# A change to a kernel

A Trainium2 kernel in raw Bass. Each change is traced through the code before it is run; then its result is given, and at the end why.

## The inputs

From the reference program:

~~~python
kernel_name = 'mk_decoder_postln_d2_seqx_r4_89a94b'
~~~

The reference program's inputs, by name, type and shape:

~~~text
x: float32 [8, 256, 512]
ctx_2048: float32 [8, 256, 512]
L0_attn_w_qkv: float32 [1536, 512]
L0_attn_w_out: float32 [512, 512]
L0_xattn_Wq: float32 [512, 512]
L0_xattn_bq: float32 [512]
L0_xattn_Wkv: float32 [512, 1024]
L0_xattn_bkv: float32 [1024]
L0_xattn_Wp: float32 [512, 512]
L0_xattn_bp: float32 [512]
L0_ffn_W0: float32 [2048, 512]
L0_ffn_bias0: float32 [2048]
L0_ffn_W1: float32 [512, 2048]
L0_ffn_bias1: float32 [512]
L1_attn_W_in: float32 [512, 1024]
L1_attn_conv_w: float32 [512, 512, 4]
L1_attn_conv_b: float32 [512]
L1_attn_W_x: float32 [512, 160]
L1_attn_W_dt: float32 [128, 512]
L1_attn_b_dt: float32 [512]
L1_attn_A_log: float32 [512, 16]
L1_attn_D: float32 [512]
L1_attn_W_out: float32 [512, 512]
L1_xattn_Wq: float32 [512, 512]
L1_xattn_Wg: float32 [512, 512]
L1_xattn_bg: float32 [512]
L1_xattn_Wkv: float32 [1024, 512]
L1_xattn_Wo: float32 [512, 512]
L1_ffn_gate: float32 [8, 512]
L1_ffn_expert_bias: float32 [8]
L1_ffn_w1: float32 [8, 256, 512]
L1_ffn_w2: float32 [8, 512, 256]
L1_ffn_w3: float32 [8, 256, 512]
L1_ffn_shared_w1: float32 [256, 512]
L1_ffn_shared_w2: float32 [512, 256]
L1_ffn_shared_w3: float32 [256, 512]
~~~

## The kernel

This version passes the check below. Parts that the changes do not touch are left out, as marked.

~~~python
from contextlib import ExitStack
import concourse.bass as bass
from concourse import mybir
F32 = mybir.dt.float32
F16 = mybir.dt.float16
BF16 = mybir.dt.bfloat16
I16 = mybir.dt.int16
ALU = mybir.AluOpType
ACT = mybir.ActivationFunctionType
AX = mybir.AxisListType
P = 128
B, S, D = 8, 256, 512
T = B * S
TT = T // P
TB = S // P
KD = D // P
H, HD = 16, 32
HQ = P // HD
EPS = 1e-5
SCALE = 1.0 / float(HD) ** 0.5
# ... lines 21 to 23 left out
ONE = 1
class Chain:
    def __init__(self, eng, sem, per=0, turn=0):
        self.eng, self.sem, self.per, self.turn, self.n = eng, sem, per, turn, 0
    def __call__(self, ins):
        self.n += 1
        ins.then_inc(self.sem, 1)
        self.eng.wait_ge(self.sem, ONE + self.turn * self.per + self.n)
    def end(self):
        assert self.n == self.per, (self.n, self.per)
def normalise(v, chain, y, out, ln, n):
    for t in range(TB):
        ins = v.bn_stats(ln.stats[:, t, :], y[:, t, :])
    chain(ins)
    v.sem_inc(ln.stats_seen, 1)
    for t in range(TB):
        ins = v.bn_aggr(ln.moments[:, t, :], ln.stats[:, t, :])
# ... lines 41 to 44 left out
        ins = v.tensor_scalar(out[:, t, :], y[:, t, :], ln.moments[:, t, 0:1], ln.rstd[:, t:t + 1],
                              ALU.subtract, ALU.mult)
# ... lines 47 to 63 left out
def spread(row, n):
    return row.rearrange("p (o d) -> p o d", o=1).to_broadcast([P, n, row.shape[-1]])
def each(col, n):
    return col.rearrange("p (h o) -> p h o", o=1).to_broadcast([P, col.shape[-1], n])
def transpose_tokens(pe, dst, src, ident):
    for t in range(TB):
        for c in range(KD):
            ins = pe.transpose(dst[:, c, t * P:(t + 1) * P], src[:, t, c * P:(c + 1) * P], ident[:, :])
    return ins
def to_features(pe, dst, w, at, xT, tiles=KD):
    for m in range(tiles):
        for c in range(KD):
            ins = pe.matmul(dst[:, m, :], w[:, c, at + m * P:at + (m + 1) * P], xT[:, c, :],
                            start=(c == 0), stop=(c == KD - 1))
    return ins
def to_tokens(pe, dst, xT, w, at=0, width=D, tiles=KD, first=True, last=True):
    for t in range(TB):
        for c in range(tiles):
            ins = pe.matmul(dst[:, t, :], xT[:, c, t * P:(t + 1) * P], w[:, c, at:at + width],
                            start=(first and c == 0), stop=(last and c == tiles - 1))
# ... lines 84 to 86 left out
def inverse_roots(g, ln):
    g.memset(ln.minus_half[:, :], -0.5).then_inc(ln.half_set, 1)
    g.wait_ge(ln.half_set, ONE + 1)
    with g.Fori(0, B) as n:
        inverse_root(g, ln, n)
def stream(sp, load, store):
    load(0, 0)
    with sp.Fori(0, B // 2 - 1) as pair:
# ... lines 95 to 101 left out
class Phase:
# ... lines 103 to 118 left out
    def sb(self, name, shape, dt=F32):
        return self.stack.enter_context(self.nc.sbuf_tensor(f"{self.name}_{name}", shape, dt))
    def ps(self, name, shape, dt=F32):
        return self.stack.enter_context(self.nc.psum_tensor(f"{self.name}_{name}", shape, dt))
    def sem(self, name, start=ONE):
        self.sems.append(self.stack.enter_context(self.nc.semaphore(f"{self.name}_{name}")))
        if start:
            self.nc.gpsimd.sem_inc(self.sems[-1], start)
# ... lines 127 to 136 left out
def self_attention(nc, A, x_in, x_out):
    with Phase(nc, "sa") as p:
# ... lines 139 to 148 left out
        prob = [p.sb(f"prob{s}", [P, HQ, 3, P]) for s in (0, 1)]
        probT = [p.sb(f"probT{s}", [P, HQ, P]) for s in range(3)]
        top = p.sb("top", [P, HQ, 2])
        neg = [p.sb(f"neg{s}", [P, HQ, 2]) for s in (0, 1)]
        total = p.sb("total", [P, TB, H])
        inv = p.sb("inv", [P, TB, H])
# ... lines 155 to 160 left out
        sc = p.ps("sc", [P, 3, D])
        tp = p.ps("tp", [P, HQ, P])
# ... lines 163 to 197 left out
        def _(pe):
            pe.wait_ge(consts, ONE + 32)
            pe.wait_ge(w_loaded, ONE + 16)
            with pe.Fori(0, B // 2) as pair:
                for s in (0, 1):
# ... lines 203 to 213 left out
                    for i, (at, ps_ready) in enumerate(((0, q_ps), (D, k_ps))):
                        dst = wide[1 - i][:, :, :].rearrange("p t (a s) -> p (t a) s", s=S)
                        for m in range(KD):
                            for c in range(KD):
                                ins = pe.matmul(dst[:, m, :], w_qkv[:, c, at + m * P:at + (m + 1) * P],
# ... lines 219 to 226 left out
                    def scores(r):
                        pe.wait_ge(sc_read, ONE + n * HQ + r)
                        rows = slice(r * HD, (r + 1) * HD)
                        for j in range(HQ):
                            pe.matmul(sc[:, 0, j * P:(j + 1) * P], q[rows, j, 0:P], k[rows, j, 0:P],
                                      start=True, stop=True, tile_position=(r * HD, 0))
                        for j in range(HQ):
                            ins = pe.matmul(sc[:, 1 + j // 2, (j % 2) * S:(j % 2 + 1) * S], q[rows, j, P:S],
                                            k[rows, j, :], start=True, stop=True, tile_position=(r * HD, 0))
                        ins.then_inc(sc_ps, 1)
                    def values(r):
                        pe.wait_ge(prob_ready, ONE + n * HQ + r + 1)
                        for part in range(3):
                            g = (n * HQ + r) * 3 + part
                            pe.wait_ge(tp_sb, ONE + g)
                            for j in range(HQ):
                                ins = pe.transpose(tp[:, j, :], prob[r % 2][:, j, part, :], ident[:, :])
                            ins.then_inc(tp_ps, 1)
                        pe.wait_ge(tp_sb, ONE + (n * HQ + r) * 3 + 3)
                        for j in range(HQ):
                            h = j * HQ + r
                            cols = slice(h * HD, (h + 1) * HD)
                            pe.matmul(wide[0][:, 0, cols], probT[0][:, j, :], val[:, 0, cols], start=True, stop=True)
                            pe.matmul(wide[0][:, 1, cols], probT[1][:, j, :], val[:, 0, cols], start=True, stop=False)
                            ins = pe.matmul(wide[0][:, 1, cols], probT[2][:, j, :], val[:, 1, cols], start=False, stop=True)
                        ins.then_inc(o_ps, 1)
# ... lines 253 to 255 left out
                    for r in range(HQ):
                        if r + 1 < HQ:
                            scores(r + 1)
                        values(r)
# ... lines 260 to 273 left out
        def _(act):
            with act.Fori(0, B // 2) as pair:
                for s in (0, 1):
# ... lines 277 to 291 left out
                    for r in range(HQ):
# ... lines 293 to 297 left out
                        for j in range(HQ):
                            h = j * HQ + r
                            act.activation(prob[r % 2][:, j, 0, :], masked[:, j, 0, :], ACT.Exp, scale=SCALE,
                                           bias=neg[r % 2][:, j, 0:1], accum_out=total[:, 0, h:h + 1])
                            ins = act.activation(prob[r % 2][:, j, 1:3, :].rearrange("p a b -> p (a b)"),
                                                 masked[:, j, 1:3, :].rearrange("p a b -> p (a b)"), ACT.Exp,
                                                 scale=SCALE, bias=neg[r % 2][:, j, 1:2],
                                                 accum_out=total[:, 1, h:h + 1])
# ... lines 306 to 310 left out
        def _(v):
            v.wait_ge(consts, ONE + 32)
            with v.Fori(0, B // 2) as pair:
                for s in (0, 1):
                    n = pair * 2 + s
                    chain = Chain(v, chain_v, 2 * HQ + 2 + 2, n)
                    def soften(r):
                        v.wait_ge(sc_ps, ONE + n * HQ + r + 1)
                        v.wait_ge(prob_ready, ONE + n * HQ + r)
                        v.tensor_tensor(masked[:, :, 0, :], sc[:, 0, :].rearrange("p (j c) -> p j c", c=P),
                                        mask[:, 0:1, :].to_broadcast([P, HQ, P]), ALU.add)
                        chain(v.tensor_tensor(masked[:, :, 1:3, :].rearrange("p j a c -> p j (a c)"),
                                              sc[:, 1:3, :].rearrange("p b (j c) -> p (b j) c", c=S),
                                              mask[:, 1:3, :].rearrange("p (o a) c -> p o (a c)", o=1)
                                              .to_broadcast([P, HQ, S]), ALU.add))
                        v.sem_inc(sc_read, 1)
                        v.tensor_reduce(top[:, :, 0], masked[:, :, 0, :], AX.X, ALU.max)
                        chain(v.tensor_reduce(top[:, :, 1], masked[:, :, 1:3, :].rearrange("p j a c -> p j (a c)"),
                                              AX.X, ALU.max))
                        v.tensor_scalar(neg[r % 2][:, :, :], top[:, :, :], -SCALE, None, ALU.mult)\
                            .then_inc(neg_ready, 1)
                    def copies(r):
                        for part in range(3):
                            v.wait_ge(tp_ps, ONE + (n * HQ + r) * 3 + part + 1)
                            v.wait_ge(o_ps, ONE + n * HQ + r)
                            v.tensor_copy(probT[part][:, :, :], tp[:, :, :]).then_inc(tp_sb, 1)
# ... lines 337 to 341 left out
                    chain(v.reciprocal(inv[:, :, :], total[:, :, :]))
                    v.wait_ge(o_ps, ONE + (n + 1) * HQ)
                    v.wait_ge(oT_ps, ONE + n)
                    v.tensor_tensor(o[:, :, :].rearrange("p t (h d) -> p (t h) d", d=HD),
                                    wide[0][:, :, :].rearrange("p t (h d) -> p (t h) d", d=HD),
                                    inv[:, :, :].rearrange("p t (h o) -> p (t h) o", o=1)
                                    .to_broadcast([P, TB * H, HD]), ALU.mult).then_inc(o_sb, 1)
                    v.wait_ge(y_ps, ONE + n + 1)
                    chain(v.tensor_tensor(y[:, :, :], wide[1][:, :, :], x[s][:, :, :], ALU.add))
                    v.sem_inc(x_free[s], 1)
# ... lines 352 to 354 left out
def quantise_rows(v, chain, ps, bias, raw, peak, scale, inverse, factor):
    heads = lambda a: a.rearrange("p t (h d) -> p (t h) d", d=HD)
    chain(v.tensor_tensor(raw[:, :, :], ps[:, :, :], bias.rearrange("p (o d) -> p o d", o=1).to_broadcast([P, TB, D]),
                          ALU.add))
    chain(v.tensor_reduce(peak[:, :], heads(raw[:, :, :]), AX.X, ALU.max, apply_absolute_value=True))
    chain(v.tensor_scalar(scale[:, :], peak[:, :], factor / 127.0, 1e-8, ALU.mult, ALU.max))
    chain(v.reciprocal(inverse[:, :], scale[:, :]))
    if factor != 1.0:
        chain(v.tensor_scalar(inverse[:, :], inverse[:, :], factor, None, ALU.mult))
    chain(v.tensor_tensor(heads(raw[:, :, :]), heads(raw[:, :, :]),
                          inverse[:, :].rearrange("p (h o) -> p h o", o=1).to_broadcast([P, TB * H, HD]), ALU.mult))
def cross_projections(nc, A, x_in, keep):
    with Phase(nc, "xp") as p:
# ... lines 368 to 376 left out
        peak = p.sb("peak", [P, TB * H])
        scale = [p.sb(f"scale{i}", [P, TB * H]) for i in (0, 1)]
        inverse = p.sb("inverse", [P, TB * H])
# ... lines 380 to 382 left out
        k_split = [p.sb(f"k_split{s}", [P, TB, H, 3, HD], BF16) for s in (0, 1)]
        vT = p.sb("vT", [P, KD, T])
        vT_int = p.sb("vT_int", [P, KD, T], BF16)
# ... lines 386 to 402 left out
        def _(sp):
            sp.dma_start(keep.ident[:, :], A["ident"]).then_inc(consts, 16)
# ... lines 405 to 416 left out
            def keep_k(pair, s):
                n = pair * 2 + s
                sp.wait_ge(k_split_ready, ONE + n + 1)
                sp.dma_start(keep.k_hat[:, bass.ds(n * TB, TB), :, :, :].rearrange("p t h a d -> p (t h a d)"),
# ... lines 421 to 425 left out
        def _(pe):
            pe.wait_ge(consts, ONE + 64)
            with pe.Fori(0, B // 2) as pair:
                for s in (0, 1):
# ... lines 430 to 432 left out
                    for t in range(TB):
                        for c in range(KD):
                            ins = pe.transpose(wide[0][:, :, :].rearrange("p t (a s) -> p (t a) s", s=S)[:, c, t * P:(t + 1) * P],
                                               x[s][:, t, c * P:(c + 1) * P], keep.ident[:, :])
# ... lines 437 to 460 left out
            for i in range(TT // TB):
                if i >= 2:
                    pe.wait_ge(vt_read, ONE + i - 1)
                for t in range(TB):
                    for m in range(KD):
                        at = (i * TB + t) * P
                        ins = pe.transpose(vt_ps[i % 2][:, t, m * P:(m + 1) * P], vT_int[:, m, at:at + P],
                                           keep.ident_b[:, :])
                ins.then_inc(vt_ready, 1)
        @block.scalar
        def _(act):
            act.wait_ge(consts, ONE + 64)
            act.activation(keep.ident_b[:, :], keep.ident[:, :], ACT.Copy).then_inc(keep.ident_b_ready, 1)
            with act.Fori(0, B) as n:
# ... lines 475 to 478 left out
            for i in range(TT // TB):
                act.wait_ge(vt_ready, ONE + i + 1)
                act.activation(keep.v_int[:, i * TB:(i + 1) * TB, :].rearrange("p t d -> p (t d)"),
# ... lines 482 to 484 left out
        def _(v):
            v.wait_ge(consts, ONE + 64)
            with v.Fori(0, B // 2) as pair:
                for s in (0, 1):
# ... lines 489 to 493 left out
                    quantise_rows(v, chain, wide[2], b_k[:, :], raw, peak, scale[0], inverse, 1.0)
                    v.sem_inc(k_raw, 1)
# ... lines 496 to 498 left out
                    v.wait_ge(q_ps, ONE + n + 1)
                    quantise_rows(v, chain, wide[1], b_q[:, :], raw, peak, scale[1], inverse, SCALE)
                    v.sem_inc(q_raw, 1)
                    v.tensor_scalar(keep.q_int[:, bass.ds(n * TB, TB), :], raw[:, :, :], ROUND, ROUND,
                                    ALU.add, ALU.subtract)
                    chain(v.tensor_scalar(keep.q_scale[:, bass.ds(n * TB, TB), :],
                                          scale[1][:, :].rearrange("p (t h) -> p t h", h=H), 1.0, None, ALU.mult))
                    v.wait_ge(v_ps, ONE + n + 1)
                    for m in range(KD):
                        ins = v.tensor_scalar(vT[:, m:m + 1, bass.ds(n * S, S)],
                                              wide[0][:, :, :].rearrange("p t (a s) -> p (t a) s", s=S)[:, m:m + 1, :],
                                              b_v[:, m:m + 1], None, ALU.add)
                    ins.then_inc(v_sb, 1)
                    v.wait_ge(v_sb, ONE + n + 1)
                    chain.end()
            end = Chain(v, tail)
            end(v.tensor_reduce(v_peak[:, :], vT[:, :, :], AX.X, ALU.max, apply_absolute_value=True))
            end(v.tensor_scalar(keep.v_scale[:, :], v_peak[:, :], 1.0 / 127.0, 1e-8, ALU.mult, ALU.max))
            end(v.reciprocal(v_inv[:, :], keep.v_scale[:, :]))
            for m in range(KD):
                ins = v.tensor_scalar(vT[:, m, :], vT[:, m, :], v_inv[:, m:m + 1], ROUND, ALU.mult, ALU.add)
            end(ins)
            v.tensor_scalar(vT_int[:, :, :], vT[:, :, :], ROUND, None, ALU.subtract).then_inc(v_int_ready, 1)
        @block.gpsimd
        def _(g):
            with g.Fori(0, B // 2) as pair:
                for s in (0, 1):
                    n = pair * 2 + s
                    chain = Chain(g, chain_g, 5, n)
                    part = lambda i: k_split[s][:, :, :, i, :].rearrange("p t h d -> p (t h) d")
                    heads = lambda a: a[:, :, :].rearrange("p t (h d) -> p (t h) d", d=HD)
                    g.wait_ge(k_int_ready, ONE + n + 1)
                    chain(g.tensor_tensor(heads(k_val), heads(k_int), scale[0][:, :].rearrange("p (h o) -> p h o", o=1)
                                          .to_broadcast([P, TB * H, HD]), ALU.mult))
                    g.wait_ge(k_kept[s], ONE + pair * 16)
                    g.sem_inc(waited, 1)
                    chain(g.tensor_scalar(part(0), heads(k_val), 1.0, None, ALU.mult))
                    chain(g.tensor_tensor(heads(k_rest), heads(k_val), part(0), ALU.subtract))
                    g.sem_inc(waited, 1)
                    chain(g.tensor_scalar(part(1), heads(k_rest), 1.0, None, ALU.mult))
                    chain(g.tensor_tensor(part(2), heads(k_rest), part(1), ALU.subtract))
                    g.sem_inc(k_split_ready, 1)
                    chain.end()
KEYS = 1024
SLOTS = 3
GROUP = 8
GROUPS = TT // GROUP
PREPS = 2 * TT // GROUP
EVERY = TT // PREPS
USES = TT * GROUPS + PREPS
class Transposes:
    def __init__(self):
        self.order = []
        for t in range(TT):
            self.order += [(t, 0)] + ([(None, t // EVERY)] if t % EVERY == 0 else []) + [(t, 1)]
        self.by = {}
        for u, (t, g) in enumerate(self.order):
            self.by[u] = "a" if t is not None and g == 1 else "v"
        self.count = {e: sum(x == e for x in self.by.values()) for e in "av"}
    def use(self, t, g):
        return self.order.index((t, g))
    def copied(self, eng, sems, h, u):
        e = self.by[u % USES]
        eng.wait_ge(sems[e], ONE + h * self.count[e] + sum(self.by[i] == e for i in range(u + 1)))
def cross_heads(nc, keep):
    tr = Transposes()
# ... lines 565 to 581 stand in the diff
        tp = p.ps("tp", [P, GROUP * P], BF16)
        o = p.ps("o", [P, TT, HD])
        scores_ready = p.sem("scores_ready"); bias_ready = p.sem("bias_ready"); exp_done = p.sem("exp_done")
        tp_ready = p.sem("tp_ready")
        copied = {"a": p.sem("copied_by_scalar"), "v": p.sem("copied_by_vector")}
        tile_done = p.sem("tile_done"); o_read = p.sem("o_read")
        rep_ready = p.sem("rep_ready"); head_ready = p.sem("head_ready"); chain_v = p.sem("chain_v"); chain_o = p.sem("chain_o")
# ... lines 589 to 615 stand in the diff
                    b = (g * GROUP + j) % TT
# ... lines 617 to 687 stand in the diff
                eng.wait_ge(copied[tr.by[u]], ONE + h * tr.count[tr.by[u]] + sum(tr.by[i] == tr.by[u] for i in range(u + 1)))
                eng.sem_inc(head_ready, 1)
                return
            if t >= 2:
                eng.wait_ge(tile_done, ONE + h * TT + t - 1)
            else:
                eng.wait_ge(tile_done, ONE + h * TT)
            tr_out(probT[t % 2][:, g * GROUP:(g + 1) * GROUP, :].rearrange("p b q -> p (b q)"),
                   tp[:, :].bitcast(I16)).then_inc(copied[tr.by[u]], 1)
# ... lines 697 to 720 stand in the diff
            for g in range(PREPS):
                v.wait_ge(tp_ready, ONE + g + 1)
                dst = (qT if g < PREPS // 2 else kT)[0]
                at = (g * GROUP * P) % T
                copy(dst[:, at:at + GROUP * P], tp[0:3 * HD, :]).then_inc(head_ready, 1)
            def finish(h, s):
                chain = Chain(v, chain_o, 2, h)
                v.wait_ge(tile_done, ONE + (h + 1) * TT)
                chain(v.tensor_tensor(both[:, :], total[s][:, 0, :], total[s][:, 1, :], ALU.add))
                chain(v.reciprocal(inv[:, :], both[:, :]))
                v.tensor_tensor(keep.o[:, :, bass.ds(h * HD, HD)], o[:, :, :],
# ... lines 732 to 768 stand in the diff
                for a in range(3):
                    g.tensor_copy(q_rep[:, :, a, :], keep.q_int[:, :, bass.ds(h * HD, HD)])
                g.tensor_copy(k_rep[:, :, :, :].rearrange("p t a d -> p t (a d)"),
                              keep.k_hat[:, :, bass.ds(h, 1), :, :].rearrange("p t h a d -> p t (h a d)"))\
                    .then_inc(rep_ready, 1)
# ... lines 774 to 791 stand in the diff
        b = p.sb("b", [P, D])
        x = [p.sb(f"x{s}", [P, TB, D]) for s in (0, 1)]
        o = [p.sb(f"o{s}", [P, TB, D]) for s in (0, 1)]
        xb = p.sb("xb", [P, TB, D])
        oT = p.sb("oT", [P, KD, S])
        y = p.sb("y", [P, TB, D])
        y_out = [p.sb(f"y_out{s}", [P, TB, D]) for s in (0, 1)]
        ln = Norm(p)
        oT_psum = [p.ps(f"oT_psum{s}", [P, KD, S]) for s in (0, 1)]
        y_psum = [p.ps(f"y_psum{s}", [P, TB, D]) for s in (0, 1)]
        w_loaded = p.sem("w_loaded")
        x_loaded = [p.sem(f"x_loaded{s}") for s in (0, 1)]
        o_loaded = [p.sem(f"o_loaded{s}") for s in (0, 1)]
        stored = [p.sem(f"stored{s}") for s in (0, 1)]
        oT_ps = p.sem("oT_ps"); oT_sb = p.sem("oT_sb"); y_ps = p.sem("y_ps"); y_read = p.sem("y_read")
        xb_ready = p.sem("xb_ready"); y_done = p.sem("y_done"); chain_v = p.sem("chain_v")
        block = p.block()
        @block.sync
        def _(sp):
            sp.dma_start(w[:, :, :], tiled(A["L0_xattn_Wp"])).then_inc(w_loaded, 16)
            sp.dma_start(b[:, :], over_partitions(A["L0_xattn_bp"], D)).then_inc(w_loaded, 16)
            def load(pair, s):
                n = pair * 2 + s
                sp.wait_ge(oT_ps, ONE + pair * 2)
                sp.dma_start(o[s][:, :, :].rearrange("p t d -> p (t d)"),
                             keep.o[:, bass.ds(n * TB, TB), :].rearrange("p t d -> p (t d)")).then_inc(o_loaded[s], 16)
                sp.wait_ge(xb_ready, ONE + pair * 2)
                sp.dma_start(x[s][:, :, :], tokens(x_in, n)).then_inc(x_loaded[s], 16)
            def store(pair, s):
                sp.wait_ge(y_done, ONE + pair * 2 + s + 1)
                sp.dma_start(tokens(x_out, pair * 2 + s), y_out[s][:, :, :]).then_inc(stored[s], 16)
            stream(sp, load, store)
            for s in (0, 1):
                sp.wait_ge(stored[s], ONE + 16 * (B // 2))
        @block.gpsimd
        def _(g):
            g.memset(ln.minus_half[:, :], -0.5).then_inc(ln.half_set, 1)
            g.wait_ge(ln.half_set, ONE + 1)
            g.wait_ge(w_loaded, ONE + 32)
            with g.Fori(0, B // 2) as pair:
                for s in (0, 1):
                    n = pair * 2 + s
                    g.wait_ge(x_loaded[s], ONE + pair * 16 + 16)
                    g.wait_ge(y_read, ONE + n)
                    g.tensor_tensor(xb[:, :, :], x[s][:, :, :],
# ... lines 837 to 840 left out
        def _(pe):
            pe.wait_ge(w_loaded, ONE + 32)
            def transposes(s, n, pair):
                pe.wait_ge(o_loaded[s], ONE + pair * 16 + 16)
                pe.wait_ge(oT_sb, ONE + pair * 2)
                for t in range(TB):
                    for c in range(KD):
                        ins = pe.transpose(oT_psum[s][:, c, t * P:(t + 1) * P], o[s][:, t, c * P:(c + 1) * P],
                                           keep.ident[:, :])
                ins.then_inc(oT_ps, 1)
            with pe.Fori(0, B // 2) as pair:
# ... lines 852 to 862 left out
        def _(act):
            with act.Fori(0, B // 2) as pair:
                for s in (0, 1):
# ... lines 866 to 868 left out
                    for m in range(KD):
                        ins = act.activation(oT[:, m, :], oT_psum[s][:, m, :], ACT.Copy, scale=keep.v_scale[:, m:m + 1])
                    ins.then_inc(oT_sb, 1)
        @block.vector
        def _(v):
            with v.Fori(0, B // 2) as pair:
                for s in (0, 1):
# ... lines 876 to 881 left out
                    v.sem_inc(y_read, 1)
# ... lines 883 to 885 left out
def cross_attention(nc, A, x_in, x_out):
    with Phase(nc, "xa") as keep:
        keep.ident = keep.sb("ident", [P, P])
        keep.ident_b = keep.sb("ident_b", [P, P], BF16)
        keep.q_int = keep.sb("q_int", [P, TT, D], BF16)
        keep.k_hat = keep.sb("k_hat", [P, TT, H, 3, HD], BF16)
        keep.v_int = keep.sb("v_int", [P, TT, D], BF16)
        keep.q_scale = keep.sb("q_scale", [P, TT, H])
        keep.v_scale = keep.sb("v_scale", [P, KD])
        keep.ident_b_ready = keep.sem("ident_b_ready")
        cross_projections(nc, A, x_in, keep)
        keep.o = keep.sb("o", [P, TT, D])
        cross_heads(nc, keep)
        cross_output(nc, A, x_in, x_out, keep)
def gelu_ffn(nc, A, x_in, x_out):
# ... lines 901 to 903 left out
    with Phase(nc, "gf") as p:
# ... lines 905 to 960 left out
        def _(pe):
            pe.wait_ge(consts, ONE + 48)
            with pe.Fori(0, B // 2) as pair:
                for s in (0, 1):
# ... lines 965 to 969 left out
                    for m in range(KF):
                        if m % 2 == 0 and m // 2 >= 3:
                            pe.wait_ge(hid_sb, ONE + n * HALVES + m // 2 - 2)
                        elif m % 2 == 0:
# ... lines 974 to 991 left out
        def _(act):
# ... lines 993 to 997 left out
            with act.Fori(0, B // 2) as pair:
                for s in (0, 1):
# ... lines 1000 to 1003 left out
                    for m in range(KF):
                        if m % 2 == 0:
                            act.wait_ge(hid_ps, ONE + n * HALVES + m // 2 + 1)
                        ins = act.activation(hid[s][:, m, :], hid_psum[m // 2 % 3][:, m % 2, :], ACT.Gelu,
                                             bias=b0[:, m:m + 1])
# ... lines 1009 to 1011 left out
        def _(v):
# ... lines 1013 to 1019 left out
            with v.Fori(0, B // 2) as pair:
                for s in (0, 1):
# ... lines 1022 to 1025 left out
                    v.sem_inc(y_read, 1)
                    chain(v.tensor_tensor(y[:, :, :], x[s][:, :, :], e[:, :, :], ALU.add))
                    v.sem_inc(x_free[s], 1)
# ... lines 1029 to 1031 left out
def state_space(nc, A, x_in, x_out):
# ... lines 1033 to 1036 left out
    with Phase(nc, "ss") as p:
# ... lines 1038 to 1114 left out
        def _(pe):
# ... lines 1116 to 1118 left out
            with pe.Fori(0, B // 2) as pair:
# ... lines 1120 to 1162 left out
        def _(act):
            act.wait_ge(consts, ONE + 80)
            act.activation(flat(a[:, :, :]), flat(a[:, :, :]), ACT.Exp).then_inc(a_ready, 1)
            act.wait_ge(a_ready, ONE + 2)
            act.wait_ge(padded, ONE + 1)
            with act.Fori(0, B) as n:
# ... lines 1169 to 1182 left out
                act.activation(flat(soft[:, :, :]), flat(soft[:, :, :]), ACT.Exp, scale=-1.0).then_inc(exp_z, 1)
                act.wait_ge(exp_z, ONE + n + 1)
                act.activation(flat(soft[:, :, :]), flat(soft[:, :, :]), ACT.Ln, bias=1.0).then_inc(soft_ready, 1)
                act.wait_ge(delta_ready, ONE + n + 1)
                for m in range(KD):
                    act.wait_ge(scanned, ONE + n * KD + m)
                    for i in range(N):
                        ins = act.activation(decay[:, i, 1:], delta[:, m, 1:], ACT.Exp, scale=a[:, m, i:i + 1])
                    ins.then_inc(decay_ready, 1)
        @block.gpsimd
        def _(g):
            g.memset(ln.minus_half[:, :], -0.5).then_inc(ln.half_set, 1)
            g.wait_ge(ln.half_set, ONE + 1)
            with g.Fori(0, B // 2) as pair:
# ... lines 1197 to 1206 left out
        def _(v):
# ... lines 1208 to 1212 left out
            with v.Fori(0, B // 2) as pair:
                for s in (0, 1):
# ... lines 1215 to 1236 left out
                    for m in range(KD):
# ... lines 1238 to 1244 left out
                        chain(v.tensor_reduce(soft[:, m, :], state[:, :, :].rearrange("p n t -> p t n"), AX.X, ALU.add))
# ... lines 1246 to 1250 left out
                    v.sem_inc(x_free[s], 1)
# ... lines 1252 to 1254 left out
def linear_attention(nc, A, x_in, x_out):
    SMALL = 1e-6
    with Phase(nc, "la") as p:
# ... lines 1258 to 1276 left out
        z = p.sb("z", [P, TB * H])
# ... lines 1278 to 1323 left out
        def _(pe):
            pe.wait_ge(consts, ONE + 64)
            pe.wait_ge(ones_set, ONE + 1)
            with pe.Fori(0, B // 2) as pair:
                for s in (0, 1):
# ... lines 1329 to 1334 left out
                    to_tokens(pe, w[1], cT[s], w_kv, at=D).then_inc(v_ps, 1)
# ... lines 1336 to 1370 left out
        def _(act):
            act.preload_act_table_set("exp_and_others")
            with act.Fori(0, B) as n:
                act.wait_ge(low_ready, ONE + n * 2 + 1)
                act.activation(low[:, :], low[:, :], ACT.Exp).then_inc(low_exp, 1)
# ... lines 1376 to 1380 left out
                act.activation(low[:, :], low[:, :], ACT.Exp).then_inc(low_exp, 1)
                act.wait_ge(g_raw, ONE + n + 1)
                act.activation(flat(g[:, :, :]), flat(g[:, :, :]), ACT.Tanh, scale=0.5).then_inc(g_sb, 1)
# ... lines 1384 to 1386 left out
        def _(v):
            v.memset(ones[:, :], 1.0).then_inc(ones_set, 1)
            v.wait_ge(consts, ONE + 64)
            with v.Fori(0, B // 2) as pair:
                for s in (0, 1):
                    n = pair * 2 + s
                    chain = Chain(v, chain_v, 3 + 3, n)
                    def feature_map(i, ps_ready, src, dst, ready):
# ... lines 1395 to 1397 left out
                        v.scalar_tensor_tensor(flat(dst[:, :, :]), flat(src[:, :, :]), 0.0, low[:, :],
# ... lines 1399 to 1408 left out
                    chain(v.tensor_scalar(z[:, :].rearrange("p (t h) -> p t h", t=TB), kv_psum[:, 0:TB, 0:H], SMALL, 2.0,
# ... lines 1410 to 1412 left out
                    v.tensor_tensor(o[:, :, :].rearrange("p t (h d) -> p (t h) d", d=HD),
                                    w[2][:, :, :].rearrange("p t (h d) -> p (t h) d", d=HD), each(z[:, :], HD), ALU.mult)\
# ... lines 1415 to 1422 left out
                    v.sem_inc(x_free[s], 1)
# ... lines 1424 to 1426 left out
def experts(nc, A, x_in, x_out):
    E = 8
    HID = 256
    KH = HID // P
    with Phase(nc, "ex") as p:
# ... lines 1432 to 1438 left out
        bias = p.sb("bias", [P, E])
        order = p.sb("order", [P, E])
        ident = p.sb("ident", [P, P])
        ident_b = p.sb("ident_b", [P, P], BF16)
        x = [p.sb(f"x{s}", [P, TB, D]) for s in (0, 1)]
        xT = p.sb("xT", [P, KD, S])
        score = p.sb("score", [P, TB, E])
# ... lines 1446 to 1463 left out
        tp = [p.ps(f"tp{i}", [P, KD, S], BF16) for i in (0, 1)]
# ... lines 1465 to 1475 left out
        def _(sp):
            sp.dma_start(ident[:, :], A["ident"]).then_inc(consts, 16)
            sp.dma_start(order[:, :], A["order"]).then_inc(consts, 16)
            sp.dma_start(bias[:, :], over_partitions(A["L1_ffn_expert_bias"], E)).then_inc(consts, 16)
# ... lines 1480 to 1498 left out
        def _(pe):
            pe.wait_ge(consts, ONE + 64)
            pe.wait_ge(ident_ready, ONE + 1)
            with pe.Fori(0, B // 2) as pair:
                for s in (0, 1):
# ... lines 1504 to 1517 left out
                    def expand(e):
                        i = e % 2
                        pe.wait_ge(xe_ready, ONE + n * E + e + 1)
                        transpose_tokens(pe, tp[i], xe[i], ident_b).then_inc(tp_ps, 1)
# ... lines 1522 to 1543 left out
        def _(act):
            act.wait_ge(consts, ONE + 64)
            act.activation(ident_b[:, :], ident[:, :], ACT.Copy).then_inc(ident_ready, 1)
            with act.Fori(0, B // 2) as pair:
                for s in (0, 1):
# ... lines 1549 to 1552 left out
                    act.activation(flat(score[:, :, :]), up1[1][:, 0, 0:TB * E], ACT.Exp, scale=-1.0).then_inc(r_exp, 1)
                    act.wait_ge(up_ps, ONE + n * UPS + 1)
                    act.activation(flat(shared1[:, :, :]), flat(up1[0][:, :, :]), ACT.Silu).then_inc(act_ready, 1)
                    for e in range(E):
                        act.wait_ge(tp_ps, ONE + n * E + e + 1)
                        act.activation(flat(xeT[e % 2][:, :, :]), flat(tp[e % 2][:, :, :]), ACT.Copy).then_inc(tp_sb, 1)
# ... lines 1559 to 1562 left out
        def _(v):
            v.wait_ge(consts, ONE + 64)
            with v.Fori(0, B // 2) as pair:
                for s in (0, 1):
# ... lines 1567 to 1569 left out
                    chain(v.tensor_scalar(score[:, :, :], score[:, :, :], 1.0, None, ALU.add))
                    chain(v.reciprocal(score[:, :, :], score[:, :, :]))
                    chain(v.tensor_tensor(left[:, :, :], score[:, :, :], spread(bias[:, :], TB), ALU.add))
                    for turn in range(2):
                        chain(v.tensor_reduce(best[:, :], left[:, :, :], AX.X, ALU.max))
                        chain(v.tensor_tensor(same[:, :, :], left[:, :, :], each(best[:, :], E), ALU.is_equal))
                        chain(v.tensor_tensor(same[:, :, :], same[:, :, :], spread(order[:, :], TB), ALU.mult))
                        chain(v.tensor_reduce(best[:, :], same[:, :, :], AX.X, ALU.max))
                        dst = (pick, picked)[turn]
                        chain(v.tensor_tensor(dst[:, :, :], same[:, :, :], each(best[:, :], E), ALU.is_equal))
                        if turn == 0:
# ... lines 1581 to 1583 left out
                    chain(v.tensor_tensor(weight[:, :, :], pick[:, :, :], score[:, :, :], ALU.mult))
# ... lines 1585 to 1603 left out
                    v.sem_inc(x_free[s], 1)
# ... lines 1605 to 1607 left out
def decoder(nc, A, out):
    stages = (self_attention, cross_attention, gelu_ffn, state_space, linear_attention, experts)
    x = A["x"]
    for stage in stages:
        y = out if stage is experts else nc.dram_tensor(f"x_after_{stage.__name__}", [T, D], F32, kind="Internal").ap()
        stage(nc, A, x, y)
        x = y
def layouts(i):
# ... lines 1616 to 1619 left out
    keep = np.stack([late, early, late], 1)
    return {
        "x": c(f["x"].reshape(T, D)),
        "w_qkvT": c(f["L0_attn_w_qkv"].T), "w_outT": c(f["L0_attn_w_out"].T),
        "ctxT": c(f["ctx_2048"].reshape(T, D).T),
        **{k: f[k] for k in ("L0_xattn_Wq", "L0_xattn_bq", "L0_xattn_Wkv", "L0_xattn_bkv", "L0_xattn_Wp", "L0_xattn_bp")},
        "W0T": c(f["L0_ffn_W0"].T), "W1T": c(f["L0_ffn_W1"].T),
# ... lines 1627 to 1629 left out
        "wqT": c(f["L1_xattn_Wq"].T), "wgT": c(f["L1_xattn_Wg"].T), "wkvT": c(f["L1_xattn_Wkv"].T),
        "woT": c(f["L1_xattn_Wo"].T), "L1_xattn_bg": f["L1_xattn_bg"],
        "blocks": np.kron(np.eye(HQ), np.ones((HD, HD))).astype(np.float32),
        "block_sums": np.kron(np.eye(HQ), np.ones((HD, 1))).astype(np.float32),
        "routerT": c(f["L1_ffn_gate"].T), "L1_ffn_expert_bias": f["L1_ffn_expert_bias"],
# ... lines 1635 to 1637 left out
        "s1T": c(f["L1_ffn_shared_w1"].T), "s3T": c(f["L1_ffn_shared_w3"].T), "s2T": c(f["L1_ffn_shared_w2"].T),
        "order": np.tile(np.arange(8, 0, -1, dtype=np.float32), (P, 1)),
        "ident": np.eye(P, dtype=np.float32),
        "window_mask": np.where(keep > 0, 0.0, NEG).astype(np.float32),
    }
def kernel(**inputs):
# ... lines 1644 to 1650 left out
    out = nc.dram_tensor("out", [T, D], F32, kind="ExternalOutput").ap()
# ... lines 1652 to 1654 left out
~~~

## The check

Each version is built for the chip and then run in the instruction-level simulator with its race detector on. The run must end, and the outputs must be finite and agree with the reference within bounds. A version can fail by a data race, a semaphore race, a deadlock, NaN or inf, wrong values, a read of memory that it has not written, or a refusal by the build. The simulator fills memory that was never written with NaN and refuses most reads of bytes that still belong to an earlier tile.

## Change 1, to the kernel above

~~~diff
--- before.py
+++ after.py
@@ -565,17 +565,17 @@
     with Phase(nc, "xh") as p:
         q_rep = p.sb("q_rep", [P, TT, 3, HD], BF16)
         k_rep = p.sb("k_rep", [P, TT, 3, HD], BF16)
-        qT = [p.sb(f"qT{s}", [3 * HD, T], BF16) for s in (0, 1)]
-        kT = [p.sb(f"kT{s}", [3 * HD, T], BF16) for s in (0, 1)]
-        v_head = [p.sb(f"v_head{s}", [P, TT, HD], BF16) for s in (0, 1)]
-        scale = [p.sb(f"scale{s}", [P, TT]) for s in (0, 1)]
-        minus = [p.sb(f"minus{s}", [P, TT]) for s in (0, 1)]
+        qT = [p.sb(f"qT{s}", [3 * HD, T], BF16) for s in range(SLOTS)]
+        kT = [p.sb(f"kT{s}", [3 * HD, T], BF16) for s in range(SLOTS)]
+        v_head = [p.sb(f"v_head{s}", [P, TT, HD], BF16) for s in range(SLOTS)]
+        scale = [p.sb(f"scale{s}", [P, TT]) for s in range(SLOTS)]
+        minus = [p.sb(f"minus{s}", [P, TT]) for s in range(SLOTS)]
         prob = [p.sb(f"prob{s}", [P, 2 * KEYS], I16) for s in (0, 1)]
         probT = [p.sb(f"probT{s}", [P, TT, P], BF16) for s in (0, 1)]
         top = p.sb("top", [P, 2])
         low = p.sb("low", [P, 1])
         bias = [p.sb(f"bias{s}", [P, 1]) for s in (0, 1)]
-        total = [p.sb(f"total{s}", [P, 2, TT]) for s in (0, 1)]
+        total = [p.sb(f"total{s}", [P, 2, TT]) for s in range(SLOTS)]
         both = p.sb("both", [P, TT])
         inv = p.sb("inv", [P, TT])
         sc = [p.ps(f"sc{i}", [P, KEYS]) for i in range(SLOTS)]
@@ -589,27 +589,21 @@
         waited = p.sem("waited"); v_ready = p.sem("v_ready")
         block = p.block()
         def heads(eng, body):
-            body(0, 0, False)
-            with eng.Fori(0, H // 2 - 1) as pair:
-                body(pair * 2 + 1, 1, False)
-                body(pair * 2 + 2, 0, False)
-            body(H - 1, 1, True)
+            body(0, 0)
+            with eng.Fori(0, (H - 1) // SLOTS) as turn:
+                for j in range(1, SLOTS + 1):
+                    body(turn * SLOTS + j, j % SLOTS)
+        def row(s, i):
+            return sc[(2 * TT * s + i) % SLOTS]
         @block.tensor
         def _(pe):
-            pe.wait_ge(keep.ident_b_ready, ONE + 1)
-            def score(s, t, half, h):
-                i = 2 * t + half
-                if i >= SLOTS:
-                    pe.wait_ge(exp_done, ONE + h * 2 * TT + i - SLOTS + 1)
-                else:
-                    pe.wait_ge(exp_done, ONE + h * 2 * TT - (1 if isinstance(h, int) and h > 0 and i == 0 else 0))
+            def score(s, i):
+                t, half = i // 2, i % 2
                 for c in range(2):
                     at = half * KEYS + c * D
-                    ins = pe.matmul(sc[i % SLOTS][:, c * D:(c + 1) * D], qT[s][:, t * P:(t + 1) * P],
+                    ins = pe.matmul(row(s, i)[:, c * D:(c + 1) * D], qT[s][:, t * P:(t + 1) * P],
                                     kT[s][:, at:at + D], start=True, stop=True)
                 ins.then_inc(scores_ready, 1)
-            def bank_free(h, u):
-                tr.copied(pe, copied, h, u - 1)
             def prepare(g):
                 rep = q_rep if g < PREPS // 2 else k_rep
                 for j in range(GROUP):
@@ -617,71 +611,64 @@
                     ins = pe.transpose(tp[0:3 * HD, j * P:(j + 1) * P],
                                        rep[:, b, :, :].rearrange("p a d -> p (a d)"), keep.ident_b[:, :])
                 ins.then_inc(tp_ready, 1)
-            def first_heads():
-                pe.wait_ge(rep_ready, ONE + 1)
-                for g in range(PREPS):
+            def move(h, t, g):
+                tr.copied(pe, copied, h, tr.use(t, g) - 1)
+                for j in range(GROUP):
+                    b = g * GROUP + j
+                    ins = pe.transpose(tp[:, j * P:(j + 1) * P], prob[t % 2][:, b * P:(b + 1) * P].bitcast(BF16),
+                                       keep.ident_b[:, :])
+                ins.then_inc(tp_ready, 1)
+            def values(h, s, t, g):
+                tr.copied(pe, copied, h, tr.use(t, g))
+                for j in range(GROUP):
+                    b = g * GROUP + j
+                    ins = pe.matmul(o[:, t, :], probT[t % 2][:, b, :], v_head[s][:, b, :],
+                                    start=(b == 0), stop=(b == TT - 1))
+                if g == GROUPS - 1:
+                    ins.then_inc(tile_done, 1)
+            def body(h, s):
+                first = isinstance(h, int)
+                for t in range(TT):
+                    for half in range(2):
+                        i = 2 * t + half
+                        pe.wait_ge(exp_done, ONE + h * 2 * TT + i + 1)
+                        if i + SLOTS < 2 * TT:
+                            score(s, i + SLOTS)
+                        else:
+                            if i + SLOTS == 2 * TT:
+                                pe.wait_ge(head_ready, ONE + (h + 2) * PREPS)
+                            score((s + 1) % SLOTS, i + SLOTS - 2 * TT)
+                        move(h, t, half)
+                        if half == 0:
+                            if t % EVERY == 0:
+                                tr.copied(pe, copied, h, tr.use(None, t // EVERY) - 1)
+                                pe.wait_ge(rep_ready, ONE + h + 2)
+                                prepare(t // EVERY)
+                            if t == 1:
+                                pe.wait_ge(o_read, ONE + h)
+                                values(h, s, 0, 0)
+                            if t > 0:
+                                values(h, s, t - 1, 1)
+                            elif not first:
+                                values(h - 1, (s - 1) % SLOTS, TT - 1, 1)
+                        elif t > 0:
+                            values(h, s, t, 0)
+            pe.wait_ge(keep.ident_b_ready, ONE + 1)
+            pe.wait_ge(rep_ready, ONE + 1)
+            for g in range(PREPS):
+                if g > 0:
                     pe.wait_ge(head_ready, ONE + g)
-                    prepare(g)
-                pe.wait_ge(head_ready, ONE + PREPS)
-                for t, half in ((0, 0), (0, 1), (1, 0)):
-                    score(0, t, half, 0)
-            def body(h, s, last):
-                def move(t, g):
-                    u = tr.use(t, g)
-                    bank_free(h, u)
-                    for j in range(GROUP):
-                        b = g * GROUP + j
-                        ins = pe.transpose(tp[:, j * P:(j + 1) * P], prob[t % 2][:, b * P:(b + 1) * P].bitcast(BF16),
-                                           keep.ident_b[:, :])
-                    ins.then_inc(tp_ready, 1)
-                def values(t, g):
-                    tr.copied(pe, copied, h, tr.use(t, g))
-                    for j in range(GROUP):
-                        b = g * GROUP + j
-                        ins = pe.matmul(o[:, t, :], probT[t % 2][:, b, :], v_head[s][:, b, :],
-                                        start=(b == 0), stop=(b == TT - 1))
-                    if g == GROUPS - 1:
-                        ins.then_inc(tile_done, 1)
-                for t in range(TT):
-                    pe.wait_ge(exp_done, ONE + (h * TT + t) * 2 + 1)
-                    if t + 1 < TT:
-                        score(s, t + 1, 1, h)
-                    elif not last:
-                        pe.wait_ge(head_ready, ONE + (h + 2) * PREPS)
-                        next_score(1 - s, 0, 0)
-                    move(t, 0)
-                    if t % EVERY == 0:
-                        bank_free(h, tr.use(None, t // EVERY))
-                        if not last:
-                            pe.wait_ge(rep_ready, ONE + h + 2)
-                        prepare(t // EVERY)
-                    if t > 0:
-                        values(t - 1, 1)
-                    pe.wait_ge(exp_done, ONE + (h * TT + t) * 2 + 2)
-                    if t + 2 < TT:
-                        score(s, t + 2, 0, h)
-                    elif t + 1 == TT and not last:
-                        next_score(1 - s, 0, 1)
-                        next_score(1 - s, 1, 0)
-                    move(t, 1)
-                    if t == 0:
-                        pe.wait_ge(o_read, ONE + h)
-                    values(t, 0)
-                values(TT - 1, 1)
-            def next_score(s, t, half):
-                i = 2 * t + half
-                for c in range(2):
-                    at = half * KEYS + c * D
-                    ins = pe.matmul(sc[i % SLOTS][:, c * D:(c + 1) * D], qT[s][:, t * P:(t + 1) * P],
-                                    kT[s][:, at:at + D], start=True, stop=True)
-                ins.then_inc(scores_ready, 1)
-            first_heads()
+                prepare(g)
+            pe.wait_ge(head_ready, ONE + PREPS)
+            for i in range(SLOTS):
+                score(0, i)
             heads(pe, body)
-        def copy_out(eng, tr_out, s_next, h, u):
-            t, g = tr.order[u]
+            values(H - 1, (H - 1) % SLOTS, TT - 1, 1)
+        def copy_out(eng, tr_out, s, h, t, g):
+            u = tr.use(t, g)
             eng.wait_ge(tp_ready, ONE + h * USES + u + 1 + PREPS)
             if t is None:
-                dst = (qT if g < PREPS // 2 else kT)[s_next]
+                dst = (qT if g < PREPS // 2 else kT)[(s + 1) % SLOTS]
                 at = (g * GROUP * P) % T
                 ins = tr_out(dst[:, at:at + GROUP * P], tp[0:3 * HD, :])
                 ins.then_inc(copied[tr.by[u]], 1)
@@ -697,24 +684,22 @@
         @block.scalar
         def _(act):
             copy = lambda out, src: act.activation(out, src, ACT.Copy)
-            def body(h, s, last):
-                def mine(t, g):
-                    u = tr.use(t, g)
-                    if tr.by[u] == "a":
-                        copy_out(act, copy, 1 - s, h, u)
-                def exps(t, half):
-                    act.activation(prob[t % 2][:, half * KEYS:(half + 1) * KEYS], sc[(2 * t + half) % SLOTS][:, :],
-                                   ACT.Exp, bias=bias[t % 2][:, :], scale=scale[s][:, t:t + 1],
-                                   accum_out=total[s][:, half, t:t + 1]).then_inc(exp_done, 1)
+            def exps(h, s, t, half):
+                act.activation(prob[t % 2][:, half * KEYS:(half + 1) * KEYS], row(s, 2 * t + half)[:, :],
+                               ACT.Exp, bias=bias[t % 2][:, :], scale=scale[s][:, t:t + 1],
+                               accum_out=total[s][:, half, t:t + 1]).then_inc(exp_done, 1)
+            def body(h, s):
                 for t in range(TT):
                     act.wait_ge(bias_ready, ONE + h * TT + t + 1)
-                    exps(t, 0)
+                    exps(h, s, t, 0)
                     if t > 0:
-                        mine(t - 1, 1)
-                    exps(t, 1)
-                mine(TT - 1, 1)
+                        copy_out(act, copy, s, h, t - 1, 1)
+                    elif not isinstance(h, int):
+                        copy_out(act, copy, (s - 1) % SLOTS, h - 1, TT - 1, 1)
+                    exps(h, s, t, 1)
             act.preload_act_table_set("exp_and_others")
             heads(act, body)
+            copy_out(act, copy, (H - 1) % SLOTS, H - 1, TT - 1, 1)
         @block.vector
         def _(v):
             copy = lambda out, src: v.tensor_copy(out, src)
@@ -732,37 +717,36 @@
                                 inv[:, :].rearrange("p (t o) -> p t o", o=1).to_broadcast([P, TT, HD]), ALU.mult)\
                     .then_inc(o_read, 1)
                 chain.end()
-            def body(h, s, last):
+            def maximum(h, s, i):
+                v.wait_ge(scores_ready, ONE + h * 2 * TT + i + 1)
+                return v.tensor_reduce(top[:, i % 2:i % 2 + 1], row(s, i % (2 * TT))[:, :], AX.X, ALU.max)
+            def body(h, s):
+                first = isinstance(h, int)
                 chain = Chain(v, chain_v, TT * 2 + 1, h)
-                def mine(t, g):
-                    u = tr.use(t, g)
-                    if tr.by[u] == "v":
-                        copy_out(v, copy, 1 - s, h, u)
-                def maximum(t, half):
-                    i = 2 * t + half
-                    v.wait_ge(scores_ready, ONE + h * 2 * TT + i + 1)
-                    return v.tensor_reduce(top[:, half:half + 1], sc[i % SLOTS][:, :], AX.X, ALU.max)
                 v.wait_ge(v_ready, ONE + h + 1)
                 chain(v.tensor_scalar(minus[s][:, :], scale[s][:, :], -1.0, None, ALU.mult))
-                maximum(0, 0)
                 for t in range(TT):
-                    chain(maximum(t, 1))
+                    chain(maximum(h, s, 2 * t + 1))
                     chain(v.scalar_tensor_tensor(low[:, :], top[:, 0:1], top[:, 1:2], minus[s][:, t:t + 1],
                                                  ALU.max, ALU.mult))
                     v.tensor_scalar(bias[t % 2][:, :], low[:, :], LN255, None, ALU.add).then_inc(bias_ready, 1)
-                    if t == 0 and not (isinstance(h, int) and h == 0):
-                        finish(h - 1, 1 - s)
                     if t > 0:
-                        mine(t - 1, 0)
+                        copy_out(v, copy, s, h, t - 1, 0)
                         if (t - 1) % EVERY == 0:
-                            mine(None, (t - 1) // EVERY)
+                            copy_out(v, copy, s, h, None, (t - 1) // EVERY)
+                    elif not first:
+                        copy_out(v, copy, (s - 1) % SLOTS, h - 1, TT - 1, 0)
                     if t + 1 < TT:
-                        maximum(t + 1, 0)
-                mine(TT - 1, 0)
-                if last:
-                    finish(h, s)
+                        maximum(h, s, 2 * t + 2)
+                    else:
+                        maximum(h, (s + 1) % SLOTS, 2 * TT)
+                    if t == 0 and not first:
+                        finish(h - 1, (s - 1) % SLOTS)
                 chain.end()
+            maximum(0, 0, 0)
             heads(v, body)
+            copy_out(v, copy, (H - 1) % SLOTS, H - 1, TT - 1, 0)
+            finish(H - 1, (H - 1) % SLOTS)
         @block.gpsimd
         def _(g):
             def stage_q_k(h):
@@ -774,18 +758,23 @@
             def stage_v(h, s):
                 g.tensor_copy(scale[s][:, :], keep.q_scale[:, :, bass.ds(h, 1)].rearrange("p t o -> p (t o)"))
                 g.tensor_copy(v_head[s][:, :, :], keep.v_int[:, :, bass.ds(h * HD, HD)]).then_inc(v_ready, 1)
-            def body(h, s, last):
-                if last:
-                    return
+            def body(h, s):
                 g.wait_ge(head_ready, ONE + (h + 1) * PREPS)
                 g.sem_inc(waited, 1)
                 stage_q_k(h + 1)
                 g.wait_ge(tile_done, ONE + h * TT)
                 g.sem_inc(waited, 1)
-                stage_v(h + 1, 1 - s)
+                stage_v(h + 1, (s + 1) % SLOTS)
             stage_q_k(0)
             stage_v(0, 0)
-            heads(g, body)
+            body(0, 0)
+            body(1, 1)
+            body(2, 2)
+            with g.Fori(1, (H - 1) // SLOTS) as turn:
+                for j in range(SLOTS):
+                    body(turn * SLOTS + j, j)
+            g.wait_ge(head_ready, ONE + H * PREPS)
+            g.sem_inc(rep_ready, 1)
 def cross_output(nc, A, x_in, x_out, keep):
     with Phase(nc, "xo") as p:
         w = p.sb("w", [P, KD, D])
~~~

### Trace

1. The diff, hunk by hunk.
 - Buffers: `qT`, `kT`, `v_head`, `scale`, `minus` and `total` go from 2 slots to `SLOTS` = 3. PSUM shapes are unchanged.
 - `heads`: head 0 is peeled, then `Fori(0, 5)` with three bodies per turn. `row(s, i)` picks the `sc` slot.
 - PE: `score`, `move`, `values`, `body` are rewritten. `values(TT-1, 1)` moves from the end of a head into the next head. A dummy head 16 is prepared and scored.
 - `copy_out`: takes `(t, g)`, and its destination slot is `(s + 1) % SLOTS`. The `tile_done` waits after it are unchanged context.
 - Scalar: the copy of (15,1) moves to the next head's t = 0, with a tail copy.
 - Vector: the copy of (15,0) and `finish(h-1)` run in the next head's t = 0. The next head's first maximum runs at t = 15. There are tail calls.
 - GpSimd: bodies 0 to 2 are peeled, then `Fori(1, 5)`, then a final `sem_inc(rep_ready, 1)`.

2. Constants: TT = 16, GROUPS = 2, PREPS = 4, EVERY = 4, USES = 36. Copies (t,1) belong to "a" (16 per head); the others belong to "v" (20 per head).
 Heads: turn*3+j for turn 0..4, j 1..3 gives 1..15, and j % 3 equals h % 3. GpSimd bodies are 0,1,2, then 3..14, staging heads up to 15. Both counts are complete.

3. Space. Per partition, `keep` holds 512+256+16384+49152+16384+1024+16+32768 = 116496 bytes. The `xh` buffers sum to about 51092. The total is about 167.6 KB against roughly 208 KiB usable. That closes the space question.

4. Does `row` keep the rotation across heads? The global score number is 32h+i, and 32s+i has the same residue mod 3 because s = h mod 3. PE waits `exp_done >= ONE + h*32 + i + 1` before score i+3, which reuses the bank of i. Exp i needs `bias_ready`, which follows both maxima of its tile, so both readers of the bank are finished. Closed by that wait.

5. Is `prob[t % 2]` overwritten too early? Exp (t,0) needs bias t. Vector issues bias t after copying (t-2,0), and that copy needed `tp_ready` of the transpose reading that half. Exp (t,1) follows scalar's own copy of (t-2,1). Ordered.

6. Head 0, first trips.
 - PE, i = 0: exp 0 is awaited, score 3 runs, then `move(0,0,0)`. `tr.copied(..., -1)` asks for "a" >= ONE + 0 and passes.
 - t % 4 == 0: PE waits for use 0, the v copy of (0,0). Vector reaches it at its t = 1, after maximum 3, whose score is issued. In `copy_out` t = 0 takes the else branch, `eng.wait_ge(tile_done, ONE + h * TT)`, here ONE + 0. It passes.
 - `rep_ready >= ONE + 2` comes from GpSimd body(0). `prepare(0)` runs.
 - t = 1: `values(0,0,0,0)` and `values(0,0,0,1)`; `tile_done` becomes ONE + 1.

7. A middle trip, t = 4 of head 0. PE does `move(4,0)`, then waits for vector's copy of (4,0) before `prepare(1)`. That copy needs `tile_done >= ONE + 3`, tiles 0 to 2. `values(2,1)` was issued at t = 3, so the count is present although tile 3 finishes only after this prepare. No cycle here.

8. End of head 0. `values(t-1, 1)` at t = 1..15 finishes tiles 0 to 14, so `tile_done` is ONE + 15. `values(15, 0)` runs at t = 15, half 1, without an increment. At i = 29, `head_ready >= ONE + 8` holds: four initial copies plus four in head 0, the last at vector's t = 13. Scores of head 1 are issued.
 PE's `move(0,15,1)` needs vector's copy of (15,0), which vector makes in its body 1 at t = 0. That copy waits for `tile_done >= ONE + 14`, which is met.

9. Head 1 on PE, t = 0, half 0. The order in the code is:
 - wait exp 32 and `score(1, 3)`;
 - `move(1, 0, 0)`, which needs "a" >= ONE + 16. Scalar does its 16th copy in its body 1 after exp (0,0), and that copy needs `tile_done >= ONE + 14`. It passes;
 - `tr.copied(pe, copied, h, tr.use(None, t // EVERY) - 1)`: the use is 1-1 = 0, owned by "v", so the wait is "v" >= ONE + 20 + 1, vector's copy of (0,0) of head 1;
 - `prepare(0)`;
 - only then `elif not first: values(h - 1, (s - 1) % SLOTS, TT - 1, 1)`, the sole place where tile 15 of head 0 raises `tile_done` to ONE + 16.

10. Can vector make that copy first? For h = 1, t = 0, `copy_out` waits `tile_done >= ONE + 16`. It is ONE + 15, and the missing increment sits behind PE's wait for this same copy. PE waits for v copy 21; v copy 21 waits for tile 16; tile 16's matmul is later in PE's stream.

11. Could another increment open the cycle? `tile_done` is raised only in `values` with g == GROUPS - 1, and no other printed line raises it. The "v" semaphore is raised by vector's copies alone: head 0 gives 15 tile copies (0..14), 4 preps and (15,0), which is 20. The 21st is exactly the blocked one. TensorE may pull weight loads forward, but the Trainium skill states that its matmuls keep program order, and a wait in the stream is not skipped. The cycle does not depend on timing.

12. Vector blocks even earlier. In body 1 at t = 0, after `maximum(h, s, 2)`, it calls `finish(0, 0)`, whose first wait is `v.wait_ge(tile_done, ONE + (h + 1) * TT)` = ONE + 16. The t = 1 iteration with copy (0,0) comes after it. This is a second cycle through the same PE wait.

13. Did the version before avoid this? Its `values(TT-1, 1)` ended each PE body, so `tile_done` reached ONE + 16 before the next head's `prepare(0)`. Moving it past the prepare removed that order.

14. The rest, briefly. GpSimd body(1) issues `stage_q_k(2)` once `head_ready` is ONE + 8, so `rep_ready` is no obstacle. `stage_v(2)` waits for `tile_done >= ONE + 16` and joins the stall. `v_head[(s+1) % 3]` and `scale` were last used by head h-2, covered by `tile_done >= ONE + h*16`. The dummy head 16 writes `qT[1]` and `kT[1]`, last read by head 13. `rep_ready` ONE + 17 comes from the final `sem_inc` after `head_ready >= ONE + 64`. These close.

15. Weighing. No race or unwritten read was found in the printed head-0 code, and space is ample. The circular wait at the start of head 1 is met on every schedule: PE at `prepare(0)`, vector at `finish(0)` and copy (0,0). The forecast is a deadlock, before any output of this phase.

Verdict before the run: it deadlocks (chance of passing: 2 in 100).

### Result

The version deadlocked.

~~~text
DeadlockException: Deadlock detected!
simulate(): machine quiescent with 8 timeline(s) still parked — deadlock:
  Core 0: PE waits for DVE, DVE waits for PE.
  The program has branches, so an instruction said to be still to come may never run.
  Core 0: PE is stuck at I-2830 (RegisterAlu, just before kernel.py:611): xh_copied_by_vector (Sem166) is 21 and must be >= 22. DVE I-6283 (TensorCopy, kernel.py:705) adds 1 on each pass of its loop, and DVE is stuck in that loop at I-6293; 60 more instructions would add to it.
  Core 0: DVE is stuck at I-6293 (TensorTensor, kernel.py:714): xh_tile_done (Sem167) is 16 and must be >= 17. PE I-2852 (Matmult, kernel.py:625) would add 1, but comes 17 instructions after I-2830, where PE is stuck; 48 more instructions would add to it.
  Core 0: SP is stuck at I-7734 (EventSemaphore): barrier_Pool_Activation_PE_DVE_SP_release (Sem97) is 0 and must be >= 1. PL I-7737 (EventSemaphore) would add 4, but comes 61 instructions after I-7591, where PL is stuck; 24 more instructions would add to it.
  Core 0: ACT is stuck at I-5543 (Activation, kernel.py:688): xh_bias_ready (Sem162) is 18 and must be >= 19. DVE I-6272 (TensorScalarPtr, kernel.py:732) adds 1 on each pass of its loop, and DVE is stuck in that loop at I-6293; 47 more instructions would add to it.
  Core 0: PL is stuck at I-7591 (EventSemaphore, just before kernel.py:759): xh_tile_done (Sem167) is 16 
~~~

## Trying a fix

Step 9 found this order and steps 10 and 12 the two cycles: PE at 21 of 22 is its wait for vector copy 21 before `prepare(0)`; DVE at `xh_tile_done` 16 of 17 is `finish(0, 0)` waiting for tile 15. Its `values` call must precede that wait.

~~~diff
--- before.py
+++ after.py
@@ -641,4 +641,6 @@
                         move(h, t, half)
                         if half == 0:
+                            if t == 0 and not first:
+                                values(h - 1, (s - 1) % SLOTS, TT - 1, 1)
                             if t % EVERY == 0:
                                 tr.copied(pe, copied, h, tr.use(None, t // EVERY) - 1)
@@ -650,6 +652,4 @@
                             if t > 0:
                                 values(h, s, t - 1, 1)
-                            elif not first:
-                                values(h - 1, (s - 1) % SLOTS, TT - 1, 1)
                         elif t > 0:
                             values(h, s, t, 0)
~~~

The moved `values` waits for scalar's copy 16, which `move(1, 0, 0)` already required, so it adds no cycle. Tile 15 then releases `finish` and vector's copy of (0,0), which releases `prepare(0)`. Counts and buffers stay as they were, and no other accumulation starts in `o` in between. The later heads, the dummy head and the tail have not run yet and could hide a second fault, but their recounted waits close. Chance of passing: 88 in 100.

The patched version passed the check.

The run confirms that issuing tile 15 before `prepare(0)` breaks both cycles and that the later heads, dummy head 16 and the tail complete within the bounds; it was not run on a chip. The patch cures the fault. The deferral into the next head stays, and only the order with `prepare(0)` is given up. No wait is added, since `move(h, 0, 0)` already needed the same scalar copy. The two hunks are one move and were tested together.

## Why change 1 failed

The deciding rule comes from the code: a wait blocks its in-order stream, so an increment that stands behind a wait cannot be what that wait depends on. Before the change, `values(TT - 1, 1)` ended each PE body, ahead of every wait of the next head.

The Trainium skill's "Debugging Trainium Hangs" lists an unsatisfiable set of semaphore waits as a hang cause, so a chip would hang too (not run).

The trace in hindsight. Steps 9 to 12 decided it, and they hold. The first result settles that head 0 runs up to the deferred second half of its tile 15 and that head 1's first prepare is where PE stops. The space sum in step 3 (116496 + 51092 bytes) holds. The end-of-loop doubts closed in step 14, such as the dummy head 16, were not reached in that run. The patched version leaves the prepares, the final `sem_inc(rep_ready, 1)` and its wait alone, and it passed. No finding rested on left-out lines.

To carry over. When the last work of an iteration is deferred into the next one, list every wait now standing before it in that engine's stream. For each, check whether the engine that must satisfy it first waits, directly or through another engine, for the deferred work's own increment.
